# A change to a kernel

A Trainium2 kernel in Tile. Each change is traced through the code before it is run; then its result is given, and at the end why.

## The inputs

The reference program's inputs, by name, type and shape:

~~~text
x: float32 [12500, 256]
src: int32 [200000]
dst: int32 [200000]
edge_weight: float32 [200000]
L0_gnn_W: float32 [2, 4, 256, 32]
L0_gnn_b: float32 [2, 4, 32]
L0_gnn_att: float32 [1, 4, 64]
L0_gnn_scale: float32 [2, 4, 32]
L0_gnn_offset: float32 [2, 4, 32]
L1_gnn_W_msg: float32 [512, 256]
L1_gnn_b_msg: float32 [256]
L1_gnn_W_upd: float32 [512, 256]
L1_gnn_b_upd: float32 [256]
L1_gnn_gamma: float32 [256]
L1_gnn_beta: float32 [256]
~~~

## The kernel

This version passes the check below. Parts that the changes do not touch are left out, as marked.

~~~python
from collections import defaultdict, deque
from contextlib import ExitStack
import concourse.bass as bass
import concourse.tile as tile
from concourse import mybir
from concourse._compat import with_exitstack
import concourse._compat as _compat
def _warn_once_fixed(msg, *args, **kwargs):
    kwargs.pop("level", None)
_compat.warn_once_per_call_stack = _warn_once_fixed
_compat.log.warn_once_per_call_stack = _warn_once_fixed
FT = mybir.dt.float32
FR = mybir.dt.float32r
BF = mybir.dt.bfloat16
I32 = mybir.dt.int32
AF = mybir.ActivationFunctionType
OP = mybir.AluOpType
AX = mybir.AxisListType
P = 128
D = 256
HD = 128
H = 4
GT = 14
NR = 16
RW = 4
MW = HD + H + 2
CAPR = 608
CROWS = (120, 120, 120, 120, 128)
TG = 8
BIG = 4096.0
MAGIC = 1.5 * 2.0 ** 23
GC = 9
# ... lines 33 to 61 left out
def kernel_body(
# ... lines 63 to 69 left out
    b0: bass.AP,
# ... lines 71 to 80 left out
):
    nc = tc.nc
    N = x.shape[0]
    E = src.shape[0]
    NB = -(-N // P)
    NT = -(-E // P)
    GE = GT * P
    NG = -(-E // GE)
    ROWS = NB * P
    ntile = [min(GT, NT - g * GT) for g in range(NG)]
    def nrows(t):
        return min(P, E - t * P)
# ... lines 93 to 96 left out
    consts = ctx.enter_context(tc.tile_pool(name="consts", bufs=1))
    dram = ctx.enter_context(tc.tile_pool(name="dram", bufs=1, space=bass.MemoryType.DRAM))
    NBX = NB + 1
    GR = P * NR // RW
    log = dram.tile([NB * CAPR + (NG + 1) * GR, RW * MW], FT, name="log")
    reld = dram.tile([NG, P * NR], BF, name="reld")
# ... lines 103 to 105 left out
    def bcast_row(ap1d, n):
        return ap1d.rearrange("(o n) -> o n", o=1).to_broadcast([P, n])
    srcf = consts.tile([P, NT], FT, name="srcf")
    rel = consts.tile([P, NT], FT, name="rel")
    srci = srcf.bitcast(I32)
    basei = consts.tile([1, NG], I32, name="basei")
    baseB = consts.tile([P, NG], FT, name="baseB")
    baseP = consts.tile([P, NG], FT, name="baseP")
    dcol = consts.tile([P, NG], FT, name="dcol")
# ... lines 115 to 118 left out
    iotac = consts.tile([P, P], FT, name="iotac")
# ... lines 120 to 123 left out
    pos = consts.tile([NBX, 1], FT, name="pos")
    mx = consts.tile([NBX, 1], FT, name="mx")
    over = consts.tile([NBX, 1], FT, name="over")
    nc.gpsimd.iota(dpj, pattern=[[-1, P]], base=0, channel_multiplier=1,
                   allow_small_or_imprecise_dtypes=True)
    nc.gpsimd.iota(iotac, pattern=[[1, P]], base=0, channel_multiplier=0,
                   allow_small_or_imprecise_dtypes=True)
    nc.gpsimd.iota(pcol, pattern=[[0, 1]], base=0, channel_multiplier=1,
                   allow_small_or_imprecise_dtypes=True)
    nc.vector.memset(ones, 1.0)
# ... lines 134 to 140 stand in the diff
    b0b = consts.tile([P, D], FT, name="b0b")
    atb = consts.tile([P, 2, H, 32], FT, name="atb")
    scb = consts.tile([P, D], FT, name="scb")
    ofb = consts.tile([P, D], FT, name="ofb")
    mvs = consts.tile([P, NB, 2], FT, name="mvs")
    rsd = consts.tile([P, NB], FT, name="rsd")
    nmr = consts.tile([P, NB], FT, name="nmr")
    def load_l0_consts():
        w0v = w0.rearrange("o h (c p) k -> p c (o h) k", p=P)
        for c in range(2):
            nc.scalar.dma_start(w0s[:, c], w0v[:, c])
        nc.scalar.dma_start(b0b, bcast_row(b0.rearrange("o h k -> (o h k)"), D))
        for o in range(2):
            nc.scalar.dma_start(atb[:, o], att[0:1, :, o * 32:(o + 1) * 32].to_broadcast([P, H, 32]))
# ... lines 155 to 159 left out
    with ExitStack() as l0:
        dcp = l0.enter_context(tc.tile_pool(name="dcp", bufs=1))
        meta = l0.enter_context(tc.tile_pool(name="meta", bufs=2))
        xin = l0.enter_context(tc.tile_pool(name="xin", bufs=4))
        feat = l0.enter_context(tc.tile_pool(name="feat", bufs=2))
        srt = l0.enter_context(tc.tile_pool(name="srt", bufs=2))
        msgp = l0.enter_context(tc.tile_pool(name="msgp", bufs=3))
        ps = l0.enter_context(tc.tile_pool(name="ps0", bufs=2, space=bass.MemoryType.PSUM))
        iotaw = dcp.tile([P, GR], FT, name="iotaw")
# ... lines 169 to 175 stand in the diff
        onesb = dcp.tile([P, 1], BF, name="onesb")
        less = dcp.tile([P, P], FT, name="less")
        less4 = dcp.tile([P, P], FT, name="less4")
# ... lines 179 to 184 stand in the diff
        capc = dcp.tile([P, 1], FT, name="capc")
        mid = dcp.tile([NBX, 1], FT, name="mid")
        GZ = NG // 2
        nc.gpsimd.iota(iotaw, pattern=[[1, RW], [RW, P]], base=0, channel_multiplier=0,
                       allow_small_or_imprecise_dtypes=True)
        nc.gpsimd.iota(roww, pattern=[[1, RW]], base=0, channel_multiplier=RW,
                       allow_small_or_imprecise_dtypes=True)
        nc.vector.tensor_single_scalar(lessb, dpj, 0.0, op=OP.is_lt)
        nc.vector.tensor_single_scalar(less, dpj, 0.0, op=OP.is_lt)
        nc.vector.tensor_single_scalar(less4, less, float(RW), op=OP.mult)
        nc.vector.tensor_copy(identb, ident)
        nc.vector.tensor_single_scalar(identk, ident, BIG, op=OP.mult)
        nc.vector.tensor_single_scalar(step, dpj, -1.0, op=OP.is_equal)
        nc.vector.tensor_tensor(step, ident, step, op=OP.subtract)
# ... lines 199 to 209 stand in the diff
        brow = dcp.tile([1, NG], I32, name="brow")
        bf = dcp.tile([1, NG], FT, name="bf")
        topc = dcp.tile([1, NG], FT, name="topc")
        nc.gpsimd.iota(topc, pattern=[[P, NG]], base=0, channel_multiplier=0,
                       allow_small_or_imprecise_dtypes=True)
        if NG > 1:
            nc.sync.dma_start(
                brow[:, 0:NG - 1],
                dst[0:(NG - 1) * GE].rearrange("(o g e) -> o g e", o=1, e=GE)[:, :, 0])
        nc.vector.memset(bf, 0.0)
        if NG > 2:
            nc.vector.tensor_scalar(bf[:, 1:NG - 1], brow[:, 1:NG - 1], float(N - P), None, op0=OP.min)
            nc.vector.tensor_tensor(bf[:, 1:NG - 1], bf[:, 1:NG - 1], topc[:, 1:NG - 1], op=OP.min)
# ... lines 223 to 229 stand in the diff
            return t0, nt, min(nt, E // P - t0)
        def meta_load(c):
            t0, nt, full = meta_span(c)
            raw[c] = []
            for i, ap in enumerate((src, dst, ew)):
                r = meta.tile([P, P], ap.dtype, name=f"mr{i}", bufs=1)
                if full < nt:
                    nc.vector.memset(r[:nt], 0)
                if full:
                    nc.sync.dma_start(r[:full], ap[t0 * P:(t0 + full) * P].rearrange("(r q) -> r q", q=P))
                if full < nt:
                    nc.sync.dma_start(r[full:nt, :E % P],
                                      ap[(t0 + full) * P:E].rearrange("(o q) -> o q", o=1))
                raw[c].append(r)
        def meta_tasks(c):
            t0, nt, full = meta_span(c)
            st = {}
            def pad():
                blk[c] = meta.tile([P, TC], BF, name="blk")
                em[c] = meta.tile([P, 5, TC], BF, name="em")
                if nt < TC:
                    nc.vector.memset(blk[c], -1.0)
                    nc.vector.memset(em[c], 0.0)
            def column(i):
                def f():
                    v = r = raw[c][i]
                    if i < 2:
                        v = meta.tile([P, P], FT, name=f"mf{i}", bufs=1)
                        nc.vector.tensor_copy(v[:nt], r[:nt])
                    st["pt"] = ps.tile([P, 512], FT, name="tp")
                    nc.tensor.transpose(st["pt"][:, :nt], v[:nt], ident[:nt, :nt])
                    if i == 2:
                        st["adj"] = meta.tile([P, TC], FT, name="adj", bufs=1)
                    to = (srcf[:, t0:t0 + nt], rel[:, t0:t0 + nt], None if i < 2 else st["adj"][:, :nt])[i]
                    nc.scalar.copy(to, st["pt"][:, :nt])
                return f
            def block():
                s = meta.tile([P, TC], I32, name="mi", bufs=1)
                nc.vector.tensor_copy(s[:, :nt], srcf[:, t0:t0 + nt])
                nc.vector.tensor_single_scalar(s[:, :nt], s[:, :nt], 7, op=OP.logical_shift_right)
                nc.vector.tensor_copy(blk[c][:, :nt], s[:, :nt])
                st["s"] = s
            def place():
                nc.vector.scalar_tensor_tensor(em[c][:, 1, :nt], st["s"][:, :nt], -float(P), srcf[:, t0:t0 + nt],
                                               op0=OP.mult, op1=OP.add)
                if full < nt:
                    nc.vector.memset(blk[c][E % P:, full:nt], -1.0)
            def high():
                nc.scalar.copy(em[c][:, 2, :nt], st["adj"][:, :nt])
            def rest():
                nc.vector.tensor_tensor(st["adj"][:, :nt], st["adj"][:, :nt], em[c][:, 2, :nt], op=OP.subtract)
            def mid():
# ... lines 282 to 296 stand in the diff
        def load_group(g):
            if g < NG:
                b = base_reg(g) if g else 0
                xw[g] = xin.tile([P, D], FT, name="xw")
                nc.sync.dma_start(xw[g], x[bass.ds(b, P), :])
            if g < NB:
                xb[g] = xin.tile([P, D], FT, name="xb")
                n = min(P, N - g * P)
                if n < P:
                    nc.vector.memset(xb[g], 0.0)
                nc.sync.dma_start(xb[g][:n], x[g * P:g * P + n, :])
        def feat_tasks(g):
            ww, bb = g < NG, g < NB
            o0, o1 = (0 if bb else 1), (2 if ww else 1)
            lo, hi = o0 * HD, o1 * HD
# ... lines 312 to 316 left out
            def transposes():
                tp = ps.tile([P, 512], FT, name="tp")
                if ww:
                    for c in range(2):
                        nc.tensor.transpose(tp[:, c * P:(c + 1) * P], xw[g][:, c * P:(c + 1) * P], ident)
                if bb:
                    for c in range(2):
                        nc.tensor.transpose(tp[:, (2 + c) * P:(3 + c) * P], xb[g][:, c * P:(c + 1) * P], ident)
                st["tp"] = tp
            def keep():
                xT = feat.tile([P, 4, P], FT, name="xT")
                a, z = (0 if ww else 2), (4 if bb else 2)
                nc.scalar.copy(xT[:, a:z].rearrange("p c q -> p (c q)"), st["tp"][:, a * P:z * P])
# ... lines 330 to 333 left out
            def project():
                fp = bank[g][:, 0:D] if ww else ps.tile([P, 512], FT, name="fs")[:, 0:D]
                for o in range(o0, o1):
                    for c in range(2):
                        nc.tensor.matmul(
                            fp[:, o * HD:(o + 1) * HD], st["xT"][:, (2 + c) if o == 0 else c, :],
# ... lines 340 to 342 left out
            def bias():
# ... lines 344 to 351 left out
            def mean_sum():
                st["m"] = feat.tile([P, 2 * H], FT, name="m")
                nc.vector.tensor_reduce(st["m"][:, o0 * H:o1 * H], heads(st["R"]), AX.X, OP.add)
            def att_sum():
                st["a"] = feat.tile([P, 2 * H], FT, name="a")
                nc.vector.tensor_reduce(st["a"][:, o0 * H:o1 * H], heads(st["tm"]), AX.X, OP.add)
            def centre():
                st["F"] = F3[g] = feat.tile([P, D + H], FT, name="F", bufs=4)
                m = st["m"][:, o0 * H:o1 * H]
                nc.vector.scalar_tensor_tensor(
                    heads(st["F"]), m[:, :, None].to_broadcast([P, (o1 - o0) * H, 32]), -1.0 / 32, heads(st["R"]),
# ... lines 363 to 369 left out
            def square():
                st["q"] = feat.tile([P, HD], FT, name="q")
                nc.scalar.activation(st["q"], st["F"][:, 0:HD], AF.Square)
            def var():
                st["v"] = feat.tile([P, H], FT, name="v")
                nc.vector.tensor_reduce(st["v"], st["q"].rearrange("p (h k) -> p h k", h=H), AX.X, OP.add)
            def root():
                nc.scalar.activation(st["v"], st["v"], AF.Sqrt, bias=epsh, scale=1.0 / 32)
            def rstd():
                nc.vector.reciprocal(st["v"], st["v"])
            def norm():
                c = st["F"][:, 0:HD].rearrange("p (h k) -> p h k", h=H)
                nc.vector.tensor_tensor(c, c, st["v"][:, :, None].to_broadcast([P, H, 32]), op=OP.mult)
            def scale():
                c = st["F"][:, 0:HD]
                nc.vector.tensor_tensor(c, c, scb[:, 0:HD], op=OP.mult)
            def put():
                nc.vector.tensor_tensor(st["y"][:, 0:HD], st["y"][:, 0:HD], st["F"][:, 0:HD], op=OP.add)
# ... lines 388 to 391 left out
            return ((2, transposes), (4, keep), (6, project), (7, bias), (7, k(offsets)), (8, relu),
                    (9, att_mult), (9, mean_sum), (10, att_sum), (10, centre), (11, w(leaky_n)), (11, k(leaky_s)),
                    (11, k(square)), (12, k(var)), (13, k(root)),
                    (14, k(rstd)), (14, k(norm)), (15, k(scale)), (15, k(put)), (17, k(out_y)))
        scatters, zeros = [], []
        zero = dcp.tile([P, RW * MW], FT, name="zero")
        nc.vector.memset(zero, 0.0)
        def zero_rows(r, n):
            ins = nc.sync.dma_start(log[r:r + n, :], zero[:n]).ins
            tc.declare_no_dep(ins, group="log", reason="other rows")
# ... lines 402 to 404 left out
        def sort_tasks(g):
            c, j = divmod(g, GC)
            tl = slice(j * GT, (j + 1) * GT)
            st = {}
            CH = [(0, 5), (5, 5), (10, 4)]
            def small(name, w=1, dt=FT, bufs=2, p=NBX):
                st[name] = srt.tile([p, w], dt, name=name, bufs=bufs)
                return st[name]
            def widen():
                st["bx"] = srt.tile([P, GT, NBX], BF, name="bx")
                nc.scalar.copy(st["bx"], blk[c][:, tl, None].to_broadcast([P, GT, NBX]))
            def hot():
                st["A"] = srt.tile([P, GT, NBX], BF, name="A", bufs=3)
                nc.vector.tensor_tensor(st["A"], iotab, st["bx"], op=OP.is_equal)
            def halves():
                A = st["A"]
                C = srt.tile([P, 7, NBX], BF, name="C")
# ... lines 422 to 446 stand in the diff
                nc.tensor.matmul(st["sm"][:NBX, 1:2], less[:NBX, :NBX], r, start=True, stop=True)
                for i, v in enumerate(st["C"]):
                    nc.tensor.matmul(st["V"], lessb, v, start=(i == 0), stop=False)
                nc.tensor.matmul(st["V"], r.to_broadcast([NBX, P]), less4[:NBX, :NBX],
# ... lines 451 to 465 stand in the diff
                nc.vector.tensor_scalar(small("Z", GR), iotaw[:NBX], st["b0"], None, op0=OP.is_ge)
            def place_mm(i):
                def f():
                    a, n = CH[i]
                    wp = st["w", i] = ps.tile([P, 512], FT, name="wp")
                    o = wp[:, :n * NBX]
                    for k, v in enumerate(("vh", "vl")):
                        nc.tensor.matmul(o, identb, st[v][:, None, :].to_broadcast([P, n, NBX]),
                                         start=(k == 0), stop=False)
                    nc.tensor.matmul(o, identk, st["A"][:, a:a + n],
                                     start=False, stop=True)
                return f
            def steps():
                nc.tensor.matmul(st["sm"][:NBX, 2:3], step[:NBX, :NBX], st["dl"], start=True, stop=True)
            def steps_keep():
                nc.scalar.copy(small("ds"), st["sm"][:NBX, 2:3])
            def target():
                for k in range(RW):
                    nc.tensor.matmul(st["sm"][:, 4 + k:5 + k],
                                     st["Z"][:, k * P:(k + 1) * P], st["ds"],
                                     start=True, stop=True)
            def index():
                nc.vector.tensor_tensor(small("ix", RW, I32, bufs=4, p=P), st["sm"][:, 4:4 + RW], roww, op=OP.add)
            def place_max(i):
                def f():
                    a, n = CH[i]
                    if i == 0:
                        small("sl", GT, p=P)
                    w = st.pop(("w", i))
                    for k in range(n):
                        nc.scalar.activation(small("junk", NBX, BF, p=P), w[:, k * NBX:(k + 1) * NBX], AF.Relu,
                                             bias=nbig, accum_out=st["sl"][:, a + k:a + k + 1])
# ... lines 498 to 549 stand in the diff
                def f():
                    r0, n = 3 * i, min(3, NR - 3 * i)
                    nc.scalar.copy(st["m"][:, r0:r0 + n, 0:HD + H],
                                   st.pop(("mp", i))[:, :n * (HD + H)].rearrange("p (r w) -> p r w", r=n))
                return f
            def scatter(k):
                def f():
                    ins = nc.gpsimd.indirect_dma_start(
                        out=log[:, :], out_offset=bass.IndirectOffsetOnAxis(ap=st["ix"][:, k:k + 1], axis=0),
                        in_=st["m"][:, k * RW:(k + 1) * RW].rearrange("p r w -> p (r w)"), in_offset=None).ins
                    tc.declare_no_dep(ins, group="log", reason="no two rows are the same")
                    tc.declare_no_dep(ins, group="zero", reason="other rows")
                    tc.add_to_no_dep_group("log", ins)
                    scatters.append(ins)
# ... lines 564 to 578 stand in the diff
        load_l0_consts()
        load_group(1)
        load_norm_consts()
        for r in range((NB - 1) * CAPR, NB * CAPR, P):
            zero_rows(r, min(P, NB * CAPR - r))
        nz0 = len(zeros)
        for f in meta_tasks(0):
            f()
        bp = ps.tile([P, 512], FT, name="fs")
        nc.tensor.matmul(bp[:, :NG], ones[0:1, :], bf, start=True, stop=True)
        nc.vector.tensor_copy(baseB, bp[:, :NG])
        nc.vector.tensor_scalar(baseP, baseB, pcol, None, op0=OP.add)
        nc.vector.memset(dcol, 0.0)
        if NG > 1:
            nc.vector.tensor_tensor(dcol[:, 0:NG - 1], baseB[:, 1:NG], baseB[:, 0:NG - 1], op=OP.subtract)
        work = defaultdict(list)
        for g in range(max(NG, NB)):
            t0 = TG * g
            if g > 1:
                work[t0 - 10].append(lambda g=g: load_group(g))
            if g < NG:
                for t, f in sort_tasks(g):
                    work[t0 + t].append(f)
            for t, f in feat_tasks(g):
                if f is not None:
                    work[t0 + t].append(f)
        for c in range(1, -(-NG // GC)):
            t0 = TG * GC * c
            work[t0 - 34].append(lambda c=c: meta_load(c))
            for k, f in enumerate(meta_tasks(c)):
                work[t0 - 22 + 2 * k].append(f)
# ... lines 610 to 615 left out
        lim = dcp.tile([P, 1], FT, name="lim")
        bad2 = dcp.tile([P, 1], FT, name="bad2")
        nc.vector.tensor_scalar(lim[:NBX], pcol[:NBX], NB - 0.5, 1.0e9, op0=OP.is_gt, op1=OP.mult)
        nc.vector.tensor_single_scalar(lim[:NBX], lim[:NBX], float(CAPR), op=OP.add)
        nc.vector.tensor_tensor(over, pos, lim[:NBX], op=OP.is_gt)
        nc.vector.tensor_scalar(lim[:NBX], pcol[:NBX], NB - 1.5, float(CAPR - CROWS[-1]),
                                op0=OP.is_lt, op1=OP.mult)
        nc.vector.tensor_tensor(bad2[:NBX], pos, lim[:NBX], op=OP.is_lt)
        nc.vector.tensor_tensor(over, over, bad2[:NBX], op=OP.add)
        nc.vector.tensor_scalar(lim[:NBX], pcol[:NBX], NB - 1.5, 1.0e9, op0=OP.is_gt, op1=OP.mult)
# ... lines 626 to 631 stand in the diff
    bmb = late.tile([P, D], FT, name="bmb")
    wms = late.tile([P, 4, D], FT, name="wms")
    wmc = late.tile([P, 2, D], FT, name="wmc")
    xin = ctx.enter_context(tc.tile_pool(name="xin1", bufs=8))
    wk = ctx.enter_context(tc.tile_pool(name="wk", bufs=2))
    nc.scalar.dma_start(wms, wm.rearrange("(c p) n -> p c n", p=P))
    nc.scalar.dma_start(bmb, bcast_row(bm, D))
    xw = {}
    Q = {}
# ... lines 641 to 647 left out
    def prep(g, ps, b1, b2=1):
        st = {}
        c = [slice(0, P), slice(P, D)]
        def transposes():
            tp = ps.tile([P, D], FT, name="tp", bufs=b1)
            for i in range(2):
                nc.tensor.transpose(tp[:, c[i]], xw[g][:, c[i]], ident)
            st["tp"] = tp
        def keep():
            xT = wk.tile([P, D], FT, name="xT", bufs=4)
            nc.scalar.copy(xT, st["tp"])
            Q[g] = {"xT": xT}
        def mm0():
            st["qp"] = ps.tile([P, D], FT, name="qm", bufs=b2)
# ... lines 662 to 664 left out
        def bias():
            st["qf"] = wk.tile([P, D], FT, name="qf", bufs=1)
            nc.vector.tensor_tensor(st["qf"], st["qp"], bmb, op=OP.add)
        def high():
            st["qh"] = wk.tile([P, D], FR, name="qh", bufs=3)
            nc.vector.tensor_copy(st["qh"], st["qf"])
        def low():
            ql = wk.tile([P, D], FR, name="ql", bufs=3)
            nc.vector.tensor_tensor(ql, st["qf"], st["qh"].bitcast(FT), op=OP.subtract)
            Q[g]["hl"] = (st["qh"], ql)
        def add(work, s):
# ... lines 676 to 679 left out
            work.add(s + 4, bias)
            work.add(s + 5, high, low)
        return add
    with ExitStack() as bar:
        lgp = bar.enter_context(tc.tile_pool(name="lgp", bufs=12))
        bw = bar.enter_context(tc.tile_pool(name="bw", bufs=2))
        ps = bar.enter_context(tc.tile_pool(name="ps1", bufs=2, space=bass.MemoryType.PSUM))
        iotap = ps.tile([P, P], FT, name="iotap", bufs=1)
        nc.vector.tensor_copy(iotap, iotac)
# ... lines 689 to 698 left out
        NK = len(CROWS)
        lg, oh2, sums = {}, {}, {}
        def log_load(b, k):
            r, n = b * CAPR + sum(CROWS[:k]), CROWS[k]
            lg[b, k] = lgp.tile([P, 2, RW, MW], FT, name="lg")
            ins = nc.sync.dma_start(lg[b, k][:n, 0].rearrange("p r w -> p (r w)"), log[r:r + n, :]).ins
            if b == 0:
                for p in scatters[-32:]:
                    tc.add_manual_dep(ins, p.name, sync_dep, reason="all rows are in the log")
        def log_hot(b, k):
            t, n = lg[b, k], CROWS[k]
            e = nc.vector if k == NK - 1 else nc.gpsimd
            e.tensor_tensor(t[:n, 1, :, 0:HD].rearrange("p r (h k) -> p r h k", h=H),
                            t[:n, 0, :, 0:HD].rearrange("p r (h k) -> p r h k", h=H),
                            t[:n, 0, :, HD:HD + H, None].to_broadcast([n, RW, H, 32]), op=OP.mult)
            o = oh2[b, k] = lgp.tile([P, RW, P], FT, name="o2", bufs=4)
            for r in range(RW):
                nc.vector.tensor_scalar(o[:n, r], iotap[:n], t[:n, 0, r, MW - 2:MW - 1], t[:n, 0, r, MW - 1:MW],
                                        op0=OP.is_equal, op1=OP.mult)
        def log_sum(b, k):
            t, o, n = lg.pop((b, k)), oh2.pop((b, k)), CROWS[k]
            if k == 0:
                sums[b] = ps.tile([P, D], FT, name="sum", bufs=2)
            for r in range(RW):
                nc.tensor.matmul(sums[b], o[:n, r], t[:n, :, r, 0:HD],
                                 start=(k == 0 and r == 0), stop=(k == NK - 1 and r == RW - 1))
        def log_keep(b):
# ... lines 726 to 728 left out
            nc.scalar.copy(S[q][:, i], sums.pop(b))
        bs = {}
        def heads_a(q):
            b, n = spans[q]
            A = bw.tile([P, BB, HD], FT, name="A")
            nc.vector.tensor_tensor(A[:, :n].rearrange("p b (h k) -> p b h k", h=H),
                                    S[q][:, :n, 0:HD].rearrange("p b (h k) -> p b h k", h=H),
                                    atts[:, b:b + n, :, None].to_broadcast([P, n, H, 32]), op=OP.mult)
            nc.vector.tensor_tensor(A[:, :n], A[:, :n], S[q][:, :n, HD:D], op=OP.add)
            bs[q] = {"A": A}
        def heads_s(q):
            b, n = spans[q]
            bs[q]["Q"] = S.pop(q)[:, :, 0:HD]
            nc.scalar.activation(bs[q]["Q"][:, :n], bs[q]["A"][:, :n], AF.Square)
        def heads_b(q):
            b, n = spans[q]
            v = bw.tile([P, BB * H], FT, name="v")
            nc.vector.tensor_reduce(v[:, :n * H].rearrange("p (b h) -> p b h", h=H),
                                    bs[q]["Q"][:, :n].rearrange("p b (h k) -> p b h k", h=H), AX.X, OP.add)
            bs[q]["v"] = v
        def heads_r(q):
            b, n = spans[q]
            v = bs[q]["v"]
            nc.scalar.activation(v[:, :n * H], v[:, :n * H], AF.Sqrt, bias=epsh, scale=1.0 / 32)
        def heads_c(q):
# ... lines 754 to 757 left out
            nc.vector.tensor_tensor(A3, A3, v[:, :n * H, None].to_broadcast([P, n * H, 32]), op=OP.mult)
        def heads_d(q):
# ... lines 760 to 762 left out
            e.tensor_tensor(A[:, :n], A[:, :n], scb[:, None, HD:D].to_broadcast([P, n, HD]), op=OP.mult)
            y = ys[q][:, :n, HD:D]
# ... lines 765 to 772 left out
        def root(q):
            b, n = spans[q]
            nc.scalar.activation(rsd[:, b:b + n], mvs[:, b:b + n, 1], AF.Sqrt, bias=epsn, scale=1.0)
# ... lines 776 to 783 left out
        def proj_t(b):
            q, i, n = owner[b]
            pps[b] = ps.tile([P, D], FT, name="tp")
            for c in range(2):
                nc.tensor.transpose(pps[b][:, c * P:(c + 1) * P], ys[q][:, i, c * P:(c + 1) * P], ident)
        def proj_k(b):
            xTs[b] = bw.tile([P, D], FT, name="xT", bufs=4)
            nc.scalar.copy(xTs[b], pps.pop(b))
        def proj_m(b):
            pps[b] = ps.tile([P, D], FT, name="qm", bufs=3)
# ... lines 794 to 796 left out
        def proj_s(b):
            t = bw.tile([P, D], FT, name="pt", bufs=6)
            nc.scalar.activation(t, pps.pop(b), AF.Copy, scale=rsd[:, b:b + 1])
            nc.scalar.dma_start(pd[b * P:(b + 1) * P, :], t)
        def store_x1(b):
            q, i, n = owner[b]
            t = bw.tile([P, D], FT, name="x1b", bufs=4)
            nc.scalar.activation(t, ys[q][:, i], AF.Identity, bias=nmr[:, b:b + 1], scale=rsd[:, b:b + 1])
# ... lines 805 to 810 left out
        def centre_proj():
            cs = ps.tile([P, D], FT, name="tp")
# ... lines 813 to 828 left out
        for q, (b, n) in enumerate(spans):
            t0 = (b + n) * NK + 3
            for d, f in ((0, heads_a), (1, heads_s), (2, heads_b), (3, heads_r), (4, heads_c), (5, heads_d),
                         (8, stats), (9, root), (10, rstd), (10, offset)):
                work[t0 + d].append(lambda q=q, f=f: f(q))
            work[b * NK].append(lambda q=q: load_y(q))
            for i in range(n):
                for d, f in ((8, proj_t), (9, proj_k), (11, proj_m), (13, proj_s), (13, store_x1)):
                    work[t0 + d + (NK - 1) * i].append(lambda b=b, i=i, f=f: f(b + i))
            tend = max(tend, t0 + 13 + (NK - 1) * (n - 1))
        early = Side()
        for g in range(min(2, NG)):
            early.add(tend - 30 + g, lambda g=g: load_group(g))
            prep(g, ps, 2, 3)(early, tend - 10 + 4 * g)
        if NG > 2:
# ... lines 844 to 859 left out
    with ExitStack() as l1:
        fin = l1.enter_context(tc.tile_pool(name="fin", bufs=2))
        gat = l1.enter_context(tc.tile_pool(name="gat", bufs=8))
        oh = l1.enter_context(tc.tile_pool(name="oh1", bufs=3))
        ps = l1.enter_context(tc.tile_pool(name="ps2", bufs=2, space=bass.MemoryType.PSUM))
        def finish(g):
            st = {}
            c = [slice(0, P), slice(P, D)]
            def total():
                aggs[g] = fin.tile([P, D], FT, name="ag")
                nc.scalar.copy(aggs[g], agg.pop(g))
            def shift():
                if g + 1 < NG:
                    se = fin.tile([P, P], FT, name="se")
                    nc.vector.tensor_scalar(se, dpj, dcol[:, g:g + 1], None, op0=OP.is_equal)
                    Q[g]["se"] = se
            def transposes():
                tp = ps.tile([P, D], FT, name="tp", bufs=1)
                for i in range(2):
                    nc.tensor.transpose(tp[:, c[i]], aggs[g][:, c[i]], ident)
                st["tp"] = tp
            def keep():
                st["aT"] = fin.tile([P, D], FT, name="aT")
                nc.scalar.copy(st["aT"], st["tp"])
            def upd(i):
                def f():
                    if i == 0:
                        st["up"] = ps.tile([P, D], FT, name="up", bufs=1)
                    a = Q[g]["xT"] if i < 2 else st["aT"]
                    nc.tensor.matmul(st["up"], a[:, c[i % 2]], wus[:, i, :], start=(i == 0), stop=(i == 3))
                return f
            def bias():
# ... lines 892 to 898 left out
            def aggr():
                st["mv"] = fin.tile([P, 2], FT, name="mv", bufs=4)
                st["rs"] = fin.tile([P, 1], FT, name="rs", bufs=4)
                nc.vector.bn_aggr(st["mv"], st["bst"])
            def root():
                nc.scalar.activation(st["rs"], st["mv"][:, 1:2], AF.Sqrt, bias=epsn, scale=1.0)
            def recip():
                nc.vector.reciprocal(st["rs"], st["rs"])
                st["nm"] = fin.tile([P, 1], FT, name="nm", bufs=4)
                nc.vector.scalar_tensor_tensor(st["nm"], st["mv"][:, 0:1], -1.0, st["rs"],
                                               op0=OP.mult, op1=OP.mult)
            def apply(name):
                def f():
                    nm = st["nm"]
                    y = st["h"] if name == "h" else fin.tile([P, D], FT, name=name)
                    nc.scalar.activation(y, st["h"], AF.Identity, bias=nm, scale=st["rs"])
                    st[name] = y
# ... lines 916 to 920 left out
            def add(work, s):
                rate = {NG - 2: 0.7, NG - 1: 0.5}.get(g, 1.0)
# ... lines 923 to 928 left out
                for k, f in enumerate((bias, relu, stats, aggr, root, recip, apply("h"), elem(gab, OP.mult),
# ... lines 930 to 933 left out
        def check(work, s):
            one = lambda n, w: wk.tile([P, w], FT, name=n, bufs=1)
            bad, ext = one("bad", 5), one("ext", 6)
            tail, nf = E % P, E // P
            views = [(dcol, P, 128.0)]
            if nf:
                views.append((rel[:, :nf], P, 127.0))
            if tail:
                views.append((rel[:tail, nf:NT], tail, 127.0))
# ... lines 943 to 948 left out
            def low(i):
# ... lines 950 to 957 left out
            def rows():
# ... lines 959 to 962 left out
                pf = ps.tile([P, D], FT, name="tp", bufs=1)
# ... lines 964 to 979 left out
        st = {}
# ... lines 981 to 989 left out
        def full(s):
# ... lines 991 to 1004 left out
            oTs[s] = oh.tile([P, 2 * P], FR, name="oT")
# ... lines 1006 to 1008 left out
        def stage_a(s):
            g, j, n, k = steps[s]
            t0 = g * GT + j
            o = oh.tile([P, 2, P], FT, name="o", bufs=4)
            oT = oTs.pop(s)
# ... lines 1014 to 1100 left out
def slow_path(tc, x, src, dst, ew, out, c):
    nc = tc.nc
    N, E = x.shape[0], src.shape[0]
    rn = max(r for r in range(1, P + 1) if N % r == 0)
    re = max(r for r in range(1, P + 1) if E % r == 0)
    with ExitStack() as ctx:
        dram = ctx.enter_context(tc.tile_pool(name="sdram", bufs=1, space=bass.MemoryType.DRAM))
        sb = ctx.enter_context(tc.tile_pool(name="ssb", bufs=1))
        ps = ctx.enter_context(tc.tile_pool(name="sps", bufs=1, space=bass.MemoryType.PSUM))
        table = lambda name, w, extra=0: dram.tile([N + extra, w], FT, name=name)
        gt, st, yt, at = table("s_g", D), table("s_sum", D, P), table("s_y", D), table("s_att", H)
# ... lines 1112 to 1124 left out
        def transposed(t, r, name):
            tT = sb.tile([P, 2, r], FT, name=name)
            for i in range(2):
                tp = ps.tile([P, r], FT, name="stp")
# ... lines 1129 to 1154 left out
        def norm(t, r, name):
            bst, mv, o = tile_(r, 6, name + "s"), tile_(r, 2, name + "a"), tile_(r, D, name)
# ... lines 1157 to 1161 left out
        def column(ap, i, r, name, dt):
            t = tile_(r, 1, name, dt)
            nc.sync.dma_start(t, ap.rearrange("(e o) -> e o", o=1)[bass.ds(i, r), :])
            return t
# ... lines 1166 to 1193 left out
            nc.vector.tensor_tensor(f, acc, c["b0"][:r], op=OP.add)
# ... lines 1195 to 1217 left out
            t, y, a = tile_(r, D, "st"), tile_(r, D, "sy"), tile_(r, H, "sat")
# ... lines 1219 to 1278 left out
~~~

## The check

Each version is built for the chip and then run in the instruction-level simulator with its race detector on. The run must end, and the outputs must be finite and agree with the reference within bounds. A version can fail by a data race, a semaphore race, a deadlock, NaN or inf, wrong values, a read of memory that it has not written, or a refusal by the build. The simulator fills memory that was never written with NaN and refuses most reads of bytes that still belong to an earlier tile. Tile gives a tile its slot at its first write; tiles of one tag take their slots in the order in which the code first writes them, while other ready work may be reordered; a deadlock over slots is found when the kernel is built.

## Change 1, to the kernel above

~~~diff
--- before.py
+++ after.py
@@ -134,7 +134,6 @@
     nc.vector.memset(epsh, EPS_H)
     nc.vector.memset(epsn, EPS_N)
     nc.vector.memset(pos, 0.0)
-    nc.vector.memset(mx, 0.0)
     nc.vector.tensor_single_scalar(ident, dpj, 0.0, op=OP.is_equal)
     nc.vector.tensor_single_scalar(tri, dpj, 0.0, op=OP.is_ge)
     w0s = consts.tile([P, 2, 8, 32], FT, name="w0s")
@@ -169,7 +168,7 @@
         iotab = dcp.tile([P, GT, NBX], BF, name="iotab")
         iotaq = dcp.tile([P, P, GT], BF, name="iotaq")
         iotar = dcp.tile([P, NR, GT], BF, name="iotar")
-        nlater = dcp.tile([P, GT, GT], BF, name="nlater")
+        later = dcp.tile([P, GT, GT], BF, name="later")
         identb = dcp.tile([P, P], BF, name="identb")
         identk = dcp.tile([P, P], BF, name="identk")
         lessb = dcp.tile([P, P], BF, name="lessb")
@@ -179,6 +178,7 @@
         step = dcp.tile([P, P], FT, name="step")
         pcol1 = dcp.tile([P, 1], FT, name="pcol1")
         roww = dcp.tile([P, RW], FT, name="roww")
+        begun = dcp.tile([NBX, NG], FT, name="begun")
         nbig = dcp.tile([P, 1], FT, name="nbig")
         nc.vector.memset(nbig, -BIG)
         quart = dcp.tile([P, 1], FT, name="quart")
@@ -199,11 +199,10 @@
         nc.vector.memset(onesb, 1.0)
         nc.vector.tensor_single_scalar(pcol1, pcol, 1.0, op=OP.add)
         nc.vector.tensor_copy(iotab, iotac[:, None, 0:NBX].to_broadcast([P, GT, NBX]))
-        nc.vector.tensor_copy(iotar, iotac[:, 0:NR, None].to_broadcast([P, NR, GT]))
-        nc.vector.tensor_copy(iotaq, iotac[:, :, None].to_broadcast([P, P, GT]))
-        nc.vector.tensor_tensor(nlater, iotac[:, 0:GT, None].to_broadcast([P, GT, GT]),
-                                iotac[:, None, 0:GT].to_broadcast([P, GT, GT]), op=OP.is_le)
-        nc.vector.tensor_single_scalar(nlater, nlater, 256.0, op=OP.mult)
+        nc.vector.tensor_single_scalar(iotar, iotac[:, 0:NR, None].to_broadcast([P, NR, GT]), 0.5 - NR / 2, op=OP.add)
+        nc.vector.tensor_single_scalar(iotaq, iotac[:, :, None].to_broadcast([P, P, GT]), float(NR), op=OP.mult)
+        nc.vector.tensor_tensor(later, iotac[:, 0:GT, None].to_broadcast([P, GT, GT]),
+                                iotac[:, None, 0:GT].to_broadcast([P, GT, GT]), op=OP.is_gt)
         nc.vector.tensor_scalar(quart, pcol, NB - 0.5, float(GR), op0=OP.is_gt, op1=OP.mult)
         nc.vector.tensor_single_scalar(quart, quart, 0.5 - 0.5 / RW, op=OP.add)
         nc.vector.tensor_single_scalar(capc, pcol, float(CAPR), op=OP.mult)
@@ -223,7 +222,7 @@
         nc.vector.memset(bf[:, NG - 1:NG], float(N - P))
         nc.vector.tensor_copy(basei, bf)
         TC = GC * GT
-        raw, blk, em = {}, {}, {}
+        raw, blk, em, twin = {}, {}, {}, {}
         def meta_span(c):
             t0 = c * TC
             nt = min(TC, NT - t0)
@@ -282,15 +281,36 @@
                 nc.scalar.copy(em[c][:, 3, :nt], st["adj"][:, :nt])
             def low():
                 nc.vector.tensor_tensor(em[c][:, 4, :nt], st["adj"][:, :nt], em[c][:, 3, :nt], op=OP.subtract)
-            return [pad, column(0), column(1), block, column(2), place, high, rest, mid, low]
-        def rel_group(g):
-            c, j = divmod(g, GC)
-            n = ntile[g]
-            sl = slice(g * GT, g * GT + n)
-            nc.vector.tensor_scalar(rel[:, sl], rel[:, sl], baseB[:, g:g + 1], None, op0=OP.subtract)
-            nc.vector.tensor_single_scalar(em[c][:, 0, j * GT:j * GT + n], rel[:, sl], 1.0, op=OP.add)
-            if g * GE + n * P > E:
-                nc.vector.memset(em[c][E % P:, 0, j * GT + n - 1:j * GT + n], 0.0)
+            def windows():
+                n9 = -(-nt // GT)
+                v = rel[:, t0:t0 + nt]
+                if nt == n9 * GT:
+                    v = v.rearrange("p (g t) -> p g t", t=GT)
+                    b = baseB[:, c * GC:c * GC + n9, None].to_broadcast([P, n9, GT])
+                    nc.vector.tensor_tensor(v, v, b, op=OP.subtract)
+                else:
+                    for i in range(n9):
+                        z = v[:, i * GT:min((i + 1) * GT, nt)]
+                        nc.vector.tensor_scalar(z, z, baseB[:, c * GC + i:c * GC + i + 1], None, op0=OP.subtract)
+                nc.vector.tensor_single_scalar(em[c][:, 0, :nt], rel[:, t0:t0 + nt], 1.0, op=OP.add)
+                if full < nt:
+                    nc.vector.memset(em[c][E % P:, 0, full:nt], 0.0)
+            def twins(k):
+                def f():
+                    b = blk[c].rearrange("p (g t) -> p g t", t=GT)
+                    if k == 0:
+                        e = st["e"] = meta.tile([P, GC, GT, GT], BF, name="e", bufs=1)
+                        nc.vector.tensor_tensor(e, b[:, :, :, None].to_broadcast([P, GC, GT, GT]),
+                                                b[:, :, None, :].to_broadcast([P, GC, GT, GT]), op=OP.is_equal)
+                    elif k == 1:
+                        e = st["e"]
+                        nc.vector.tensor_tensor(e, e, later[:, None].to_broadcast([P, GC, GT, GT]), op=OP.mult)
+                    else:
+                        twin[c] = meta.tile([P, GC, GT], FT, name="twin")
+                        nc.vector.tensor_reduce(twin[c], st["e"], AX.X, OP.add)
+                return f
+            return [pad, column(0), column(1), block, column(2), place, high, rest, mid, low, windows,
+                    twins(0), twins(1), twins(2)]
         xw = {}
         xb = {}
         F3 = {}
@@ -422,25 +442,16 @@
                 nc.vector.tensor_tensor(C, A[:, 0:7], A[:, 7:14], op=OP.add)
                 nc.vector.tensor_tensor(C[:, 0:3], C[:, 0:3], C[:, 3:6], op=OP.add)
                 st["C"] = [C[:, i] for i in (0, 1, 2, 6)]
-            def twins():
-                e = srt.tile([P, GT, GT], BF, name="e")
-                b = blk[c][:, tl]
-                nc.gpsimd.tensor_tensor(e, b[:, :, None].to_broadcast([P, GT, GT]),
-                                        b[:, None, :].to_broadcast([P, GT, GT]), op=OP.subtract)
-                nc.gpsimd.tensor_tensor(e, e, nlater, op=OP.add)
-                st["e"] = e
-            def twin_sum():
-                nc.vector.tensor_single_scalar(st["e"], st["e"], 0.0, op=OP.is_equal)
-                nc.vector.tensor_reduce(small("d", GT, p=P), st["e"], AX.X, OP.add)
             def ranks():
                 bank[g] = ps.tile([P, 512], FT, name="fs")
                 st["sm"] = bank[g][:, D + P:]
                 st["V"] = bank[g][:, D:D + NBX]
                 for i, v in enumerate(st["C"]):
                     nc.tensor.matmul(st["sm"][:NBX, 0:1], v, onesb, start=(i == 0), stop=(i == 3))
+            def quarter():
+                nc.scalar.activation(small("rows"), st["sm"][:NBX, 0:1], AF.Identity, bias=quart[:NBX], scale=1.0 / RW)
             def rows():
-                r = small("rows")
-                nc.vector.tensor_scalar(r, st["sm"][:NBX, 0:1], 1.0 / RW, quart[:NBX], op0=OP.mult, op1=OP.add)
+                r = st["rows"]
                 nc.vector.tensor_scalar(r, r, MAGIC, -MAGIC, op0=OP.add, op1=OP.add)
             def begins():
                 r = st["rows"]
@@ -451,15 +462,13 @@
                                  start=False, stop=True)
             def vhigh():
                 nc.scalar.copy(small("vh", NBX, BF, p=P), st["V"])
-                nc.scalar.copy(small("b0"), st["sm"][:NBX, 1:2])
+                st["b0"] = begun[:, g:g + 1]
+                nc.scalar.copy(st["b0"], st["sm"][:NBX, 1:2])
             def vlow():
                 nc.vector.tensor_tensor(small("vl", NBX, BF, p=P), st["V"], st["vh"], op=OP.subtract)
             def shift():
-                dl = small("dl")
-                nc.vector.tensor_tensor(dl, pos, st["b0"], op=OP.subtract)
-                nc.vector.tensor_tensor(dl, dl, capc[:NBX], op=OP.add)
+                nc.vector.scalar_tensor_tensor(small("dl"), pos, capc[:NBX], st["b0"], op0=OP.add, op1=OP.subtract)
                 nc.vector.tensor_tensor(pos, pos, st["rows"], op=OP.add)
-                nc.vector.tensor_tensor(mx, mx, st["b0"], op=OP.max)
                 if g == GZ - 1:
                     nc.vector.tensor_copy(mid, pos)
             def reach():
@@ -498,52 +507,54 @@
                 return f
             def split():
                 sl = st["sl"]
-                q, r, f = small("q", GT, BF, p=P), small("r", GT, BF, p=P), small("f", GT, p=P)
-                nc.vector.tensor_tensor(sl, sl, st["d"], op=OP.add)
-                nc.vector.tensor_scalar(f, sl, 1.0 / NR, 0.5 / NR - 0.5, op0=OP.mult, op1=OP.add)
-                nc.vector.tensor_scalar(q, f, MAGIC, -MAGIC, op0=OP.add, op1=OP.add)
-                nc.vector.scalar_tensor_tensor(r, q, -float(NR), sl, op0=OP.mult, op1=OP.add)
+                q, r = small("q", GT, BF, p=P), small("r", GT, BF, p=P)
+                nc.vector.scalar_tensor_tensor(sl, sl, 0.5 - NR / 2, twin[c][:, j], op0=OP.add, op1=OP.add)
+                nc.vector.tensor_scalar(q, sl, MAGIC * NR, -MAGIC * NR, op0=OP.add, op1=OP.add)
+                nc.vector.tensor_tensor(r, sl, q, op=OP.subtract)
             def hot_r():
                 st["rh"] = srt.tile([P, NR, GT], BF, name="rh")
                 nc.vector.tensor_tensor(st["rh"], iotar, st["r"][:, None, :].to_broadcast([P, NR, GT]),
                                         op=OP.is_equal)
             def goods():
-                st["mv"] = srt.tile([P, GT, NR, 5], BF, name="mv")
-                nc.gpsimd.tensor_tensor(
-                    st["mv"], st["rh"].rearrange("p r t -> p t r")[:, :, :, None].to_broadcast([P, GT, NR, 5]),
-                    em[c][:, :, tl].rearrange("p m t -> p t m")[:, :, None, :].to_broadcast([P, GT, NR, 5]),
-                    op=OP.mult)
+                st["mv"] = srt.tile([P, NR, 5, GT], BF, name="mv")
+                nc.vector.tensor_tensor(st["mv"], st["rh"][:, :, None, :].to_broadcast([P, NR, 5, GT]),
+                                        em[c][:, None, :, tl].to_broadcast([P, NR, 5, GT]), op=OP.mult)
             def hot_q():
                 st["qh"] = srt.tile([P, P, GT], BF, name="qh")
                 nc.vector.tensor_tensor(st["qh"], iotaq, st["q"][:, None, :].to_broadcast([P, P, GT]),
                                         op=OP.is_equal)
             def permute():
-                mv = st["mv"].rearrange("p t r m -> p t (r m)")
+                mv = st["mv"].rearrange("p r m t -> p (r m) t")
                 for t in range(GT):
-                    nc.tensor.matmul(st["sm"][:, 16:16 + 5 * NR], st["qh"][:, :, t], mv[:, t],
+                    nc.tensor.matmul(st["sm"][:, 16:16 + 5 * NR], st["qh"][:, :, t], mv[:, :, t],
                                      start=(t == 0), stop=(t == GT - 1))
                 st["go"] = st["sm"][:, 16:16 + 5 * NR].rearrange("p (r m) -> p r m", m=5)
             def rel_keep():
                 nc.scalar.copy(small("rs", NR, BF, p=P), st["go"][:, :, 0])
+            def rel_turn():
+                st["tp"] = ps.tile([P, 512], FT, name="tp")
+                nc.tensor.matmul(st["tp"][:NR, :P], st["rs"], identb, start=True, stop=True)
+            def rel_row():
+                nc.scalar.copy(small("rT", P, BF, p=NR), st["tp"][:NR, :P])
             def extras():
                 m = st["m"] = msgp.tile([P, NR, MW], FT, name="m")
                 nc.vector.tensor_copy(m[:, :, MW - 2], st["go"][:, :, 1])
                 nc.vector.tensor_reduce(m[:, :, MW - 1], st["go"][:, :, 2:5], AX.X, OP.add)
             def rel_out():
-                nc.sync.dma_start(reld[g].rearrange("(p r) -> p r", r=NR), st["rs"])
+                nc.sync.dma_start(reld[g].rearrange("(r p) -> r p", p=P), st["rT"])
             def rel_in():
                 st["rr"] = srt.tile([P, P * NR], BF, name="rr")
                 nc.sync.dma_start(st["rr"], bcast_row(reld[g], P * NR))
             def hot_n():
                 oT = srt.tile([P, P * NR], FT, name="oT")
                 nc.vector.tensor_scalar(oT, st["rr"], pcol1, None, op0=OP.is_equal)
-                st["oT"] = oT.rearrange("p (q r) -> p q r", r=NR)
+                st["oT"] = oT.rearrange("p (r q) -> p r q", q=P)
             def message(i):
                 def f():
                     r0, n = 3 * i, min(3, NR - 3 * i)
                     mp = st["mp", i] = ps.tile([P, 512], FT, name="mp")
                     for r in range(n):
-                        nc.tensor.matmul(mp[:, r * (HD + H):(r + 1) * (HD + H)], st["oT"][:, :, r0 + r],
+                        nc.tensor.matmul(mp[:, r * (HD + H):(r + 1) * (HD + H)], st["oT"][:, r0 + r],
                                          F3[g][:, HD:], start=True, stop=True)
                 return f
             def evict(i):
@@ -564,15 +575,15 @@
                     for p in zeros[-16:] if g >= GZ else zeros[:nz0] if g < 2 else []:
                         tc.add_manual_dep(ins, p.name, sync_dep, reason="the rows left over are zero")
                 return f
-            tasks = [(-3, widen), (-1, hot), (-1, halves), (0, lambda: rel_group(g)), (0, twins),
-                     (1, ranks), (2, rows), (2, twin_sum),
+            tasks = [(-4, widen), (-2, hot), (-2, halves), (0, ranks), (1, quarter), (2, rows),
                      (3, begins), (4, vhigh), (5, vlow), (5, shift), (5, reach), (6, place_mm(0)), (6, place_mm(1)),
                      (6, steps), (7, place_max(0)), (8, place_max(1)), (8, steps_keep), (9, place_mm(2)),
                      (10, target), (10, place_max(2)), (11, index), (11, split), (12, hot_r), (12, goods), (12, hot_q),
-                     (15, permute), (16, rel_keep), (16, extras), (17, rel_out), (19, rel_in), (22, hot_n)]
-            tasks += [(24 + i, message(i)) for i in range(6)]
-            tasks += [(25 + i, evict(i)) for i in range(6)]
-            tasks += [(27, scatter(0)), (28, scatter(1)), (29, scatter(2)), (31, scatter(3))]
+                     (14, permute), (15, rel_keep), (15, extras), (16, rel_turn), (17, rel_row), (18, rel_out),
+                     (20, rel_in), (23, hot_n)]
+            tasks += [(25 + i, message(i)) for i in range(6)]
+            tasks += [(26 + i, evict(i)) for i in range(6)]
+            tasks += [(28, scatter(0)), (29, scatter(1)), (30, scatter(2)), (32, scatter(3))]
             return tasks
         meta_load(0)
         load_group(0)
@@ -626,6 +637,7 @@
         nc.vector.tensor_single_scalar(lim[:NBX], lim[:NBX], float(CAPR - CROWS[-1]), op=OP.add)
         nc.vector.tensor_tensor(bad2[:NBX], mid, lim[:NBX], op=OP.is_gt)
         nc.vector.tensor_tensor(over, over, bad2[:NBX], op=OP.add)
+        nc.vector.tensor_reduce(mx, begun, AX.X, OP.max)
         nc.vector.tensor_single_scalar(bad2[:NBX], mx, float(GR), op=OP.is_gt)
         nc.vector.tensor_tensor(over, over, bad2[:NBX], op=OP.add)
     late = ctx.enter_context(tc.tile_pool(name="late", bufs=1))
~~~

### Trace

1. The hunks in order, without judgement.
 - Constants: the memset of `mx` goes.
 - `nlater` becomes `later` [P, GT, GT] BF, and `begun` [NBX, NG] FT is added.
 - `iotar` holds i - 7.5, `iotaq` holds 16·i, and `later` is an `is_gt` comparison.
 - A dict `twin` is added.
 - `meta_tasks`: `rel_group(g)` goes. `windows` (reads `rel`, `baseB`; writes `rel`, `em[c]` row 0) and `twins(0..2)` (tags `e`, bufs 1, and `twin`, bufs 2) are appended, giving 14 tasks.
 - `sort_tasks`, first part: per-group `twins`/`twin_sum` go, and `rows` is split into `quarter` on ScalarE and `rows` on VectorE.
 - `vhigh`/`shift`: `b0` lives in `begun[:, g:g+1]`, `dl` is one instruction, and the running max goes.
 - `split`, `goods`, `permute`: new rounding, `mv` becomes [P, NR, 5, GT], and `goods` moves to VectorE.
 - `rel_turn`/`rel_row` (PSUM tag `tp`, tag `rT`), and the `reld`, `oT` layouts become r-major.
 - The task table has new times. At the end `mx` is reduced from `begun`.

2. `mx`. Its first write is now `nc.vector.tensor_reduce(mx, begun, AX.X, OP.max)`, placed before `tensor_single_scalar(bad2[:NBX], mx, ...)`. `begun` column g is written by `nc.scalar.copy(st["b0"], st["sm"][:NBX, 1:2])` for each g < NG, since `if g < NG` appends the sort tasks. All NG columns are filled. The counts behind them are nonnegative, so dropping the max with 0 changes nothing.

3. Does the new `split` still give slot // 16 and slot % 16? For slot s it forms s - 7.5. Adding `MAGIC * NR` = 1.5·2^27, where the fp32 step is 16, rounds to a multiple of 16. s = 0: -7.5 gives q 0, r -7.5. s = 15: 7.5 gives q 0, r 7.5. s = 16: 8.5 gives q 16, r -7.5. s = 2047: 2039.5 gives q 2032, r 7.5. 2032 is 127·16 and r is a half integer below 8, so both are exact in bf16. They match `float(NR)` in `iotaq` and `0.5 - NR / 2` in `iotar`.

4. Twins. Formerly equality needed `b_t - b_t' + 256·(t <= t') == 0`, hence equal blocks and t > t'. Now `is_equal` is multiplied by `later`, which is 1 for t > t'. The count is the same, at most 13, and it is reduced into FT. `e` takes 9·14·14·2 = 3528 bytes with one buffer. Padding is -1: `blk[c]` is memset in `pad` if nt < TC, and the tail column is set in `place`, task 5, before `twins(0)`, task 11.

5. Operands. `goods` reads `rh` with steps (14, 0, 1) and `em` with steps (0, TC, 1), both SBUF and both from partition 0. Three free dims on VectorE occur in `log_hot` for k = NK-1 as well. `permute` uses `mv[:, :, t]`, 80 columns in step 14, into sm columns 16 to 95 of 128, one bank. `quarter` on ScalarE reads PSUM and a [NBX, 1] bias. No illegal placement shows.

6. Relative index. `rs` [128, 16] is stationary and `identb` is moving, so `tp[:16, :128]` holds its transpose. `rT` [16, 128] goes out as `"(r p) -> r p"`, comes back by `bcast_row`, and is viewed `"p (r q) -> p r q"`. `message` takes `st["oT"][:, r0 + r]`. The layouts agree. Values are 0 to 128, exact in bf16.

7. Buffer times at TG = 8. `tp` has two slots: feat transposes at 2, read at 4; `rel_turn` at 16, read at 17. The next group's transposes fall at 10 and the one after that at 18, so no slot is wanted while its reader is still to be written. `fs`: `ranks` of g+2 at 16, last reads of g (`rel_keep`, `extras`) at 15. `m`, three slots: written from 15, last scatter 32, group g+3 at 39. `F`, four slots: centre at 10, last message at 30, group g+4 at 42. These close. `widen` now sits at -4 for g = 0; the lines that walk `work` are left out, so nothing is rested on that.

8. Chunk timing for c >= 1. Task k runs at t0 - 22 + 2k. `windows`, k = 10, is at t0 - 2, and `twins(2)`, k = 13, is at t0 + 4. The readers are `split` at t0 + 11 and `goods` at t0 + 12, so the writers precede them. By then `baseB` has long been written.

9. Chunk 0 does not go through `work`. Who writes `baseB` before `windows` of chunk 0? The code before the loop runs:
 `for f in meta_tasks(0): f()`
 `bp = ps.tile([P, 512], FT, name="fs")`
 `nc.tensor.matmul(bp[:, :NG], ones[0:1, :], bf, start=True, stop=True)`
 `nc.vector.tensor_copy(baseB, bp[:, :NG])`.
 All fourteen tasks, `windows` among them, are issued before the `tensor_copy` that writes `baseB`.

10. Trace for c = 0. `t0 = 0`. With NT >= 126, nt = 126 and n9 = 9, so `nt == n9 * GT`, and `b = baseB[:, 0:9, None].to_broadcast([P, 9, GT])` is the second input of `nc.vector.tensor_tensor(v, v, b, op=OP.subtract)`. On the other path `baseB[:, 0:1]` is the scalar operand of `tensor_scalar`. Both read `baseB`.

11. Might an earlier write exist? `baseB` is declared `consts.tile([P, NG], FT, name="baseB")` with bufs 1. The printed constants section memsets `epsh`, `epsn`, `pos`, and the `bf` section writes `bf` and `basei`, not `baseB`. The values come from `bf` through the matmul above, so even a memset in a left-out line would only turn this into wrong windows. Before the change the subtraction sat in `rel_group(g)`, a sort task at time 0, issued from `work` after `tensor_copy(baseB, ...)`.

12. Can scheduling rescue it? Dependencies follow traced order. The read precedes the write in the code, so the later `tensor_copy` becomes the one that waits for the read (write after read), not the reverse. The subtraction therefore meets bytes with no earlier writer on every schedule. Either the tile has no slot yet, as its first write comes later, or its bytes are unwritten NaN fill.

13. Consequence if it ran on: `rel[:, 0:126]` would be NaN, and `em[0][:, 0]` with it; the one-hot multiplies in `goods` would spread it. The bad read comes before any of that, so it is met first.

14. Weighing. Rounding, twins, the transposed index and the `begun` reduction all close. The certain fault is `windows` for chunk 0 reading `baseB` ahead of its only printed write. It does not depend on timing. The expected failure is a read of never-written memory; NaN downstream is the alternative face of the same fault, and a refusal at build time for a tile with no slot is the less likely one.

Verdict before the run: it reads memory that it has not written, or goes out of bounds (chance of passing: 3 in 100).

### Result

The version read memory that it had not written, or went out of bounds.

~~~text
RuntimeError: Attempt to read data for sbuf tensor baseB_70 (id: 9) accessed memory that's uninitialized
~~~

## Trying a fix

Steps 9 to 12 already found this fault. The message's `baseB_70` is the tile `baseB` that `windows` reads for chunk 0. A repair must put its only printed write ahead of `for f in meta_tasks(0)`; moving that loop below the `tensor_copy` keeps `windows` whole.

~~~diff
--- before.py
+++ after.py
@@ -594,9 +594,9 @@
             zero_rows(r, min(P, NB * CAPR - r))
         nz0 = len(zeros)
-        for f in meta_tasks(0):
-            f()
         bp = ps.tile([P, 512], FT, name="fs")
         nc.tensor.matmul(bp[:, :NG], ones[0:1, :], bf, start=True, stop=True)
         nc.vector.tensor_copy(baseB, bp[:, :NG])
+        for f in meta_tasks(0):
+            f()
         nc.vector.tensor_scalar(baseP, baseB, pcol, None, op0=OP.add)
         nc.vector.memset(dcol, 0.0)
~~~

`bf` and `ones` are written before this point, and neither the matmul nor the copy needs a result of `meta_tasks(0)`, so `windows` now waits for a real write of `baseB`. No tile is added, and `bp` holds one of two `fs` slots until its copy, so space and slots stay as they were. What remains is a fault hidden behind the first read: a value error in `split` or the r-major index, or left-out lines that do not start at -4. Chance of passing: 86 in 100.

The patched version passed the check.

The run confirms that the order was the fault and that nothing behind it fails the check; the patched version was not run on a chip. The patch cures it: every line of the change stays, and `windows` of chunk 0 now waits for the real copy. The try asks for more than is needed where it says that the write must stand ahead of the whole loop: it need only come before `windows` of chunk 0, since no other task in the list reads `baseB`. No other printed reader of `baseB` stands before the copy.

## Why change 1 failed

Tile orders accesses as traced, as steps 11 and 12 take it and the message bears out: a copy traced after a read waits for that read and cannot supply it. In the first kernel the subtraction sat in `rel_group`, a sort task put in `work` after the copy; that order protected it.

A chip would be harmed too, by the code: the chunk 0 columns of `rel` and row 0 of `em[0]` would be formed from whatever bytes `baseB` held (not run).

The trace in hindsight. Steps 9 and 12 decided it. Recounted: 14 tasks, 126 columns in a full chunk, 3528 bytes for `e`, q 2032 for slot 2047, `windows` of later chunks at t0 - 2.

Step 12 left open whether the tile would lack a slot, and step 14 allowed a refusal at build; the result settles both, since the simulator reached the read. Step 7 rested nothing on the left-out lines that walk `work`, and step 11 allowed for a write in a left-out line; the message rules out an earlier full write. The patched version keeps the rest of the change and passed, consistent with steps 2 to 8 closing.

To carry over. When work moves from a per-group task into a list that is also run once in the set-up code, check for that first call that every tile it reads has been written by then, in the order in which the code runs.
